# A change to a kernel

A Trainium2 kernel in raw Bass. Each change is traced through the code before it is run; then its result is given, and at the end why.

## The inputs

From the reference program:

~~~python
kernel_name = 'mk_xattn_ffn_d2_seqx_r2_65d3b3'
~~~

The reference program's inputs, by name, type and shape:

~~~text
x: float32 [16, 100, 512]
ctx_1024: float32 [16, 722, 512]
mask_BxS2_bf0: bool [16, 722]
mask_BxS2_bk1: bool [16, 722]
L0_xattn_wq: float32 [512, 512]
L0_xattn_wk: float32 [512, 512]
L0_xattn_wv: float32 [512, 512]
L0_xattn_wo: float32 [512, 512]
L0_xattn_bo: float32 [512]
L0_ffn_norm_w: float32 [512]
L0_ffn_gate_w: float32 [8, 512]
L0_ffn_gate_b: float32 [8]
L0_ffn_mlp1_w: float32 [8, 1024, 512]
L0_ffn_mlp1_b: float32 [8, 1024]
L0_ffn_mlp2_w: float32 [8, 512, 512]
L0_ffn_mlp2_b: float32 [8, 512]
L1_xattn_U_w: float32 [512, 512]
L1_xattn_D_param: float32 [1, 512]
L1_ffn_wg: float32 [512, 8]
L1_ffn_W1: float32 [8, 512, 2048]
L1_ffn_b1: float32 [8, 2048]
L1_ffn_W2: float32 [8, 2048, 512]
L1_ffn_b2: float32 [8, 512]
~~~

## The kernel

This version passes the check below. Parts that the changes do not touch are left out, as marked.

~~~python
from contextlib import ExitStack
import numpy as np
import concourse.bass as bass
from concourse import mybir
F32 = mybir.dt.float32
F32R = mybir.dt.float32r
I32 = mybir.dt.int32
U8 = mybir.dt.uint8
ALU = mybir.AluOpType
ACT = mybir.ActivationFunctionType
AX = mybir.AxisListType
P = 128
BATCH, Q, D = 16, 100, 512
# ... lines 14 to 17 left out
DC = D // P
HEADS, HD = 16, 32
HPC = P // HD
TOKENS = BATCH * Q
GROUPS = 4
GT = TOKENS // GROUPS
BPG = BATCH // GROUPS
E = 8
INNER0 = 512
F1 = 2048
BLK = 256
# ... lines 29 to 43 left out
        self.eng, self.sem, self.value = eng, sem, 0
# ... lines 45 to 48 left out
class Scope(ExitStack):
# ... lines 50 to 57 left out
    def sb(self, name, shape, dt=F32):
        return self.enter_context(self.nc.sbuf_tensor(f"{self.stage}_{name}", shape, dt))
    def ps(self, name, shape, dt=F32):
        return self.enter_context(self.nc.psum_tensor(f"{self.stage}_{name}", shape, dt))
    def sem(self, name):
        self.signals.append(self.nc.alloc_semaphore(f"{self.stage}_{name}"))
        return self.signals[-1]
    def sems(self, name, n):
        return [self.sem(f"{name}{i}") for i in range(n)]
def load_constants(nc, io, k):
    with Scope(nc, "const") as s:
# ... lines 69 to 71 left out
        with nc.Block() as block:
# ... lines 73 to 77 left out
            def _(pool):
                step = Chain(pool, pool_made)
                step(pool.memset(k.ident[:, :], 1.0))
                step(pool.affine_select(out=k.ident[:, :], in_=k.ident[:, :], compare_op=ALU.is_equal, fill=0.0,
# ... lines 82 to 95 left out
def layer_norm_stats(dve, step, x, tmp, stats_done, x_loaded=None):
    for g in range(GROUPS):
        if x_loaded is not None:
            dve.wait_ge(x_loaded[g], 16)
        with dve.Fori(g * BPG, (g + 1) * BPG) as b:
            dve.bn_stats(tmp.stats[:, bass.ds(b, 1), :].rearrange("p a s -> p (a s)"),
                         x[:, bass.ds(b, 1), :].rearrange("p a d -> p (a d)")).then_inc(stats_done, 1)
# ... lines 103 to 105 left out
    step(dve.tensor_tensor(tmp.mean[:, :], even_mean, odd_mean, ALU.add))
# ... lines 107 to 109 left out
    step(dve.tensor_tensor(tmp.var[:, :], even_m2, odd_m2, ALU.add))
    step(dve.tensor_scalar(tmp.var[:, :], tmp.var[:, :], 1.0 / D, None, ALU.mult))
    step(dve.scalar_tensor_tensor(tmp.var[:, :], tmp.a[:, :], 0.25, tmp.var[:, :], ALU.mult, ALU.add))
def inverse_root(dve, step, act_ready, act_done, act_count, root, value, inv, tmp):
# ... lines 114 to 118 left out
    step(dve.tensor_scalar(tmp[:, :], tmp[:, :], -0.5, 1.5, ALU.mult, ALU.add))
# ... lines 120 to 130 left out
        self.mul2 = s.sb("mul2", [Q, BATCH])
def times(pe, out, left, right, first, last):
    (lh, ll), (rh, rl) = left, right
    pe.matmul(out, lh, rh, start=first, stop=False)
    pe.matmul(out, lh, rl, start=False, stop=False)
    return pe.matmul(out, ll, rh, start=False, stop=last)
def high(act, dst, src, func=ACT.Copy):
    return act.activation(dst, src, func)
def low(eng, dst, src, upper):
    return eng.tensor_tensor(dst, src, upper.bitcast(F32), ALU.subtract)
def wait(eng, sem, value):
    if not (isinstance(value, int) and value <= 0):
        eng.wait_ge(sem, value)
def norm_and_project(nc, io, k, name, weight, w_parts, out, steps, source=None):
    with Scope(nc, name) as s:
        n = NormBuffers(s)
        w = s.sb("w", [P, DC, D])
# ... lines 148 to 154 stand in the diff
        x_loaded = s.sems("x_loaded", GROUPS)
        stats_done, own = s.sem("stats_done"), s.sem("own")
        root_ask, root_done = s.sem("root_ask"), s.sem("root_done")
        norm_done, turn_done = s.sem("norm_done"), s.sem("turn_done")
# ... lines 159 to 165 stand in the diff
                if source is not None:
                    for g in range(GROUPS):
# ... lines 168 to 182 stand in the diff
                dve.sem_inc(turned_free, 2)
                layer_norm_stats(dve, step, k.x, n, stats_done, x_loaded if source is not None else None)
                step(dve.tensor_scalar(n.value[:, :], n.var[:, :], LN_EPS, None, ALU.add))
                inverse_root(dve, step, root_ask, root_done, 1, n.root, n.value, n.inv, n.a)
                def normalise(b, half):
                    dve.wait_ge(turn_done, b + 1)
                    dve.tensor_scalar(rows[:, half, :], row(k.x, b), n.mean[:, bass.ds(b, 1)],
                                      n.inv[:, bass.ds(b, 1)], ALU.subtract, ALU.mult).then_inc(norm_done, 1)
                def lower_rows(b, half):
                    dve.wait_ge(rows_h_ready, b + 1)
# ... lines 193 to 263 stand in the diff
                        for c in range(DC):
                            cols, at = slice(m * P, (m + 1) * P), bass.ds(g * GT, GT)
# ... lines 266 to 271 stand in the diff
    SIDES = ((0, KEYS // 2 + 1), (KEYS // 2 + 1, KEYS // 2 - 1))
    N = SIDES[0][1]
    TRIPLE = 3 * HD
    K_CHUNKS = 2 * DC
    CHUNKS = K_CHUNKS + KTILES
    FIRST = 2
    assert CHUNKS + FIRST <= HEADS
    PER = CHUNKS + 1
    PAIR = 2 * HPC
    order = [("k", 0, 0), ("k", 1, 0), ("k", 0, 1), ("k", 1, 1)] + [("v", t, 0) for t in range(KTILES)] + \
            [("k", 2, 0), ("k", 3, 0), ("k", 2, 1), ("k", 3, 1)]
    side_free = [12, 14]
    pair_made = [4, 14]
    pair_packed = [max(made, (i + 1) * PAIR - FIRST - 1) for i, made in enumerate(pair_made)]
    PARTS = (0, 1, 0), (0, 0, 1)
    with Scope(nc, "xattn0") as s:
        wk, wv = ([s.sb(f"{n}{i}", [P, DC, D], F32R) for i in range(2)] for n in ("wk", "wv"))
# ... lines 289 to 305 left out
        turned = s.ps("turned", [P, 2, D])
        heads_out = s.ps("heads_out", [P, D])
        proj = s.ps("proj", [P, D])
        wk_loaded, wv_loaded, wo_loaded, w_h_ready, w_l_ready = (
            s.sem("wk_loaded"), s.sem("wv_loaded"), s.sem("wo_loaded"), s.sem("w_h_ready"), s.sem("w_l_ready"))
        ctx_loaded, ctx_h_ready, ctx_l_ready = s.sem("ctx_loaded"), s.sem("ctx_h_ready"), s.sem("ctx_l_ready")
        proj_done, bank_free, k_h_ready = s.sem("proj_done"), s.sem("bank_free"), s.sem("k_h_ready")
        packed, q_loaded = s.sems("packed", 2), s.sems("q_loaded", 2)
        scores_done, max_ready = s.sem("scores_done"), s.sem("max_ready")
        exp_done, inv_done, probs_ready = s.sem("exp_done"), s.sem("inv_done"), s.sem("probs_ready")
        turn_done, probs_t_ready, values_done = s.sem("turn_done"), s.sem("probs_t_ready"), s.sem("values_done")
        out_t_ready, prepared_psum = s.sem("out_t_ready"), s.sem("prepared_psum")
        x_loaded, x_stored = s.sems("x_loaded", 2), s.sems("x_stored", 2)
        bo_added, x_added = s.sem("bo_added"), s.sem("x_added")
# ... lines 320 to 332 left out
        with nc.Block() as block:
            @block.sync
            def _(sp):
                def load_ctx(b):
                    sp.dma_start(ctx_t[:, :, :], io["ctx_t"][bass.ds(b, 1)].rearrange("a p c n -> p (a c) n"))\
                      .then_inc(ctx_loaded, 16)
                def load_q(b, half):
                    for group, part in enumerate(PARTS[0]):
                        for j in range(HPC):
                            dst = q_pack[group * HD:(group + 1) * HD, half, :, :].bitcast(F32)\
                                .rearrange("p (m j) q -> p j m q", j=HPC)[:, j, :, :]
                            sp.dma_start(dst, io["q_parts"][part, j * HD:(j + 1) * HD, :, bass.ds(b * Q, Q)])\
                              .then_inc(q_loaded[half], 16)
                def pack(pair):
                    for j in range(HPC):
                        for group, part in enumerate(PARTS[1]):
                            dst = k_pack[group * HD:(group + 1) * HD, pair * PAIR:(pair + 1) * PAIR, :].bitcast(F32)\
                                .rearrange("p (m j) n -> p j m n", j=HPC)[:, j, :, :]
                            sp.dma_start(dst, keys[part][j * HD:(j + 1) * HD, :, :].bitcast(F32))\
                              .then_inc(packed[pair], 16)
                def load_x(b, half):
                    sp.dma_start(x[:, half, :], row(io["x"], b)).then_inc(x_loaded[half], 16)
# ... lines 355 to 376 left out
                def batch(b, i, half, more, after):
# ... lines 378 to 380 left out
                    if more:
# ... lines 382 to 386 left out
                    sp.wait_ge(x_added, b + 1)
                    sp.dma_start(row(io["x1"], b), x[:, half, :]).then_inc(x_stored[half], 16)
# ... lines 389 to 400 left out
            def _(pool):
                def split_side(b, side):
                    pool.wait_ge(ctx_h_ready, 2 * b + (side + 1))
                    at = side_keys(side)
                    low(pool, ctx_l[:, :, at], ctx_t[:, :, at], ctx_h[:, :, at]).then_inc(ctx_l_ready, 1)
                def add_bo(i, half):
                    pool.wait_ge(x_loaded[half], 16 * i + 16)
                    pool.tensor_tensor(x[:, half, :], x[:, half, :], bo[:, :], ALU.add).then_inc(bo_added, 1)
# ... lines 409 to 422 left out
            def _(pe):
                def make_chunk(n, c, half):
# ... lines 425 to 430 left out
                    if kind == "k":
                        w = SIDES[side][1]
                        for d in range(DC):
                            mm = times(pe, out[:, 0:w], [part[:, d, m * P:(m + 1) * P] for part in wk],
                                       [part[:, d, side_keys(side)] for part in (ctx_h, ctx_l)], d == 0, d == DC - 1)
                    else:
                        w = P if m < KTILES - 1 else KLAST
                        for d in range(DC):
                            mm = times(pe, out[0:w, :], [part[:, d, m * P:m * P + w] for part in (ctx_h, ctx_l)],
                                       [part[:, d, :] for part in wv], d == 0, d == DC - 1)
                    mm.then_inc(proj_done, 1)
# ... lines 442 to 446 left out
                def turn(g, h):
                    pe.wait_ge(probs_ready, g + 1)
                    pe.wait_ge(probs_t_ready, g + 1)
                    for t in range(KTILES):
                        n = P if t < KTILES - 1 else KLAST
                        mm = pe.transpose(turned[0:n, t // 3, t % 3 * Q:(t % 3 + 1) * Q],
                                          probs[:, h % 2, t * P:t * P + n], k.ident[0:Q, 0:Q])
                    mm.then_inc(turn_done, 1)
                def times_values(g, h, half):
                    pe.wait_ge(probs_t_ready, g + 2)
                    m, j = divmod(h, HPC)
                    for t in range(KTILES):
                        n = P if t < KTILES - 1 else KLAST
                        mm = pe.matmul(heads_out[HD * j:HD * (j + 1), m * Q:(m + 1) * Q],
                                       vals[0:n, half, t, h * HD:(h + 1) * HD], probs_t[0:n, h % 2, t, :],
                                       start=(t == 0), stop=(t == KTILES - 1), tile_position=(0, HD * j))
                    mm.then_inc(values_done, 1)
                def project_out(b, n):
                    pe.wait_ge(out_t_ready, b + 2)
                    pe.wait_ge(bank_free, n + 1)
                    for c in range(DC):
                        mm = pe.matmul(proj[0:Q, :], out_t[:, c, :], wo[:, c, :], start=(c == 0), stop=(c == DC - 1))
                    mm.then_inc(proj_done, 1)
# ... lines 470 to 504 left out
                pe.sem_inc(turn_done, 2)
                pe.sem_inc(values_done, 2)
                pe.wait_ge(prepared_psum, 2)
                pe.wait_ge(w_l_ready, 1)
                pe.wait_ge(ctx_l_ready, 1)
                for c in range(CHUNKS):
                    if c == 2:
                        pe.wait_ge(ctx_l_ready, 2)
                    if c == K_CHUNKS // 2:
                        pe.wait_ge(w_l_ready, 2)
# ... lines 515 to 530 left out
            def _(act):
                def take_chunk(n, c, b_k, half):
# ... lines 533 to 544 left out
                    else:
                        w = P if m < KTILES - 1 else KLAST
                        act.activation(vals[0:w, half, m, :], proj[0:w, :], ACT.Copy).then_inc(bank_free, 1)
                def exponentials(g, h):
                    act.wait_ge(max_ready, g + 1)
                    act.wait_ge(turn_done, g + 1)
# ... lines 551 to 553 left out
                def copy_turned(g, h):
                    act.wait_ge(turn_done, g + 3)
                    act.wait_ge(values_done, g + 1)
                    act.activation(probs_t[:, h % 2, :, :].rearrange("p (s t) q -> p s (t q)", s=2),
                                   turned[:, :, 0:3 * Q], ACT.Copy).then_inc(probs_t_ready, 1)
                def split_side(b, side):
                    act.wait_ge(ctx_loaded, 16 * b + 16)
                    at = side_keys(side)
                    high(act, ctx_h[:, :, at], ctx_t[:, :, at]).then_inc(ctx_h_ready, 1)
# ... lines 563 to 581 left out
                high(act, wk[0][:, :, :], vals[:, 0, 0:DC, :]).then_inc(w_h_ready, 1)
# ... lines 583 to 585 left out
                high(act, wv[0][:, :, :], vals[:, 1, 0:DC, :]).then_inc(w_h_ready, 1)
# ... lines 587 to 601 left out
            def _(dve):
# ... lines 603 to 613 left out
                def take_chunk(n, c, half):
                    kind, m, side = order[c]
                    if kind == "k":
                        before = n * K_CHUNKS + K_CHUNKS if n is not None else 0
                        dve.wait_ge(k_h_ready, before + (k_index(c) + 1))
                        at = side_keys(side)
                        low(dve, keys[1][:, m % 2, at], bank(n, c)[:, 0:SIDES[side][1]], keys[0][:, m % 2, at])\
# ... lines 621 to 625 left out
                def step(b, h, half, more):
                    g = b * HEADS + h
                    if h <= HEADS - 2 or more:
                        maximum(g + 1, (h + 1) % HEADS)
                    if more and FIRST <= h < FIRST + CHUNKS:
# ... lines 631 to 635 left out
                    if h <= HEADS - 2 or more:
                        divide(g + 1, (h + 1) % HEADS)
                def add_output(b, n, half):
                    dve.wait_ge(proj_done, n + 1)
                    dve.wait_ge(bo_added, b + 1)
                    dve.tensor_tensor(x[:, half, :], proj[0:Q, :], x[:, half, :], ALU.add).then_inc(x_added, 1)
                    dve.wait_ge(x_added, b + 1)
                    dve.sem_inc(bank_free, 1)
                def batch(b, half, more):
                    for h in range(FIRST, HEADS + 1):
                        step(b, h, half, more)
                    if more:
                        step(b + 1, 1, 1 - half, True)
                    add_output(b, index(b, CHUNKS if more else 0), half)
                dve.sem_inc(bank_free, 1)
                dve.sem_inc(probs_t_ready, 1)
                dve.sem_inc(out_t_ready, 1)
                dve.memset(turned[:, :, :], 0.0).then_inc(prepared_psum, 1)
                dve.memset(zeros[:, :], 0.0).then_inc(prepared_psum, 1)
                dve.wait_ge(prepared_psum, 2)
                for i, w in enumerate((wk, wv)):
                    dve.wait_ge(w_h_ready, i + 1)
                    low(dve, w[1][:, :, :], vals[:, i, 0:DC, :], w[0][:, :, :]).then_inc(w_l_ready, 1)
                for c in range(CHUNKS):
                    if c == K_CHUNKS // 2:
                        dve.wait_ge(w_l_ready, 2)
# ... lines 662 to 667 left out
                with dve.Fori(0, BATCH // 2 - 1) as i:
# ... lines 669 to 672 left out
def norm_and_route(nc, io, k, name, h_all, logits, gate, rms, source=None):
    with Scope(nc, name) as s:
        n = NormBuffers(s)
        w = s.sb("w", [P, DC, E])
        rows = s.sb("rows", [Q, 2, D])
        h = s.sb("h", [Q, 2, D]) if rms else rows
        weight = s.sb("weight", [Q, D])
        rows_t = s.sb("rows_t", [P, 2, DC, Q])
        turned = s.ps("turned", [P, 2, D])
        acc = s.ps("acc", [P, 2, D])
        w_loaded, stats_done, own = s.sem("w_loaded"), s.sem("stats_done"), s.sem("own")
        root_ask, root_done = s.sem("root_ask"), s.sem("root_done")
        norm_done, h_done, turn_done = s.sem("norm_done"), s.sem("h_done"), s.sem("turn_done")
        turned_out, logits_done, logits_out, kept = (
            s.sem("turned_out"), s.sem("logits_done"), s.sem("logits_out"), s.sem("kept"))
        x_added = s.sem("x_added")
        x_loaded = s.sems("x_loaded", GROUPS)
        with nc.Block() as block:
            @block.sync
            def _(sp):
                if source is not None:
                    for g in range(GROUPS):
                        at = slice(g * BPG, (g + 1) * BPG)
                        sp.dma_start(k.x[:, at, :], source[:, at, :]).then_inc(x_loaded[g], 16)
                sp.dma_start(w[:, :, :], io[gate]).then_inc(w_loaded, 16)
                sp.dma_start(weight[:, :], io["norm_w"].partition_broadcast(Q)).then_inc(w_loaded, 16)
            @block.vector
            def _(dve):
                step = Chain(dve, own)
                layer_norm_stats(dve, step, k.x, n, stats_done, x_loaded if source is not None else None)
                step(dve.tensor_scalar(n.value[:, :], n.var[:, :], LN_EPS, None, ALU.add))
                inverse_root(dve, step, root_ask, root_done, 1, n.root, n.value, n.inv, n.a)
                if rms:
                    step(dve.tensor_tensor(n.a[:, :], n.inv[:, :], n.inv[:, :], ALU.mult))
                    step(dve.tensor_tensor(n.value[:, :], n.a[:, :], n.var[:, :], ALU.mult))
                    step(dve.tensor_scalar(n.value[:, :], n.value[:, :], RMS_EPS, None, ALU.add))
                    inverse_root(dve, step, root_ask, root_done, 2, n.root, n.value, n.inv2, n.a)
                dve.wait_ge(w_loaded, 32)
                dve.sem_inc(logits_out, 2)
                def take_logits(b, half):
                    dve.wait_ge(logits_done, b + 3)
                    dve.tensor_copy(logits[:, bass.ds(b, 1), :].rearrange("p a e -> p (a e)"),
                                    acc[0:Q, half, 0:E]).then_inc(logits_out, 1)
                with dve.Fori(0, BATCH // 2) as i:
# ... lines 717 to 726 stand in the diff
                    for half in range(2):
                        take_logits(2 * i + half, half)
# ... lines 729 to 747 stand in the diff
                act.activation(n.root[:, :], n.value[:, :], ACT.Sqrt).then_inc(root_done, 1)
                if rms:
# ... lines 750 to 763 stand in the diff
                pe.sem_inc(logits_done, 2)
                pe.wait_ge(w_loaded, 32)
                def turn(b, half):
                    pe.wait_ge(h_done if rms else norm_done, b + 1)
                    pe.wait_ge(turned_out, b + 1)
                    for c in range(DC):
                        mm = pe.transpose(turned[:, half, c * Q:(c + 1) * Q], h[:, half, c * P:(c + 1) * P],
                                          k.ident[0:Q, 0:Q])
                    mm.then_inc(turn_done, 1)
                def dot_gate(b, half):
                    pe.wait_ge(turned_out, b + 3)
                    pe.wait_ge(logits_out, b + 1)
                    for c in range(DC):
                        mm = pe.matmul(acc[0:Q, half, 0:E], rows_t[:, half, c, :], w[:, c, :],
                                       start=(c == 0), stop=(c == DC - 1))
                    mm.then_inc(logits_done, 1)
                with pe.Fori(0, BATCH // 2) as i:
                    for half in range(2):
                        turn(2 * i + half, half)
# ... lines 783 to 797 left out
def route(nc, io, k, r, name, top, bias):
    with Scope(nc, name) as s:
# ... lines 800 to 821 left out
        with nc.Block() as block:
# ... lines 823 to 846 left out
            def _(dve):
                step = Chain(dve, own)
                if bias is not None:
                    dve.wait_ge(loaded, 16)
                    step(dve.tensor_tensor(r.logits[:, :, :], r.logits[:, :, :], between(gate_bias[:, :], BATCH), ALU.add))
# ... lines 852 to 855 left out
                for i in range(top):
                    step(dve.tensor_reduce(peak[i][:, :], left[:, :, :], AX.X, ALU.max))
                    step(dve.tensor_tensor(same[:, :, :], left[:, :, :], along(peak[i][:, :], E), ALU.is_equal))
                    step(dve.tensor_scalar(t[:, :, :], same[:, :, :], -float(E), float(E), ALU.mult, ALU.add))
                    step(dve.tensor_tensor(same[:, :, :], same[:, :, :], experts, ALU.mult))
                    step(dve.tensor_tensor(t[:, :, :], t[:, :, :], same[:, :, :], ALU.add))
# ... lines 862 to 864 left out
                    if i + 1 < top:
                        step(dve.scalar_tensor_tensor(left[:, :, :], r.hot[i][:, :, :], LOWEST, left[:, :, :],
                                                      ALU.mult, ALU.add))
                if top == 2:
                    step(dve.tensor_tensor(both[:, :, :], r.hot[0][:, :, :], r.hot[1][:, :, :], ALU.add))
# ... lines 870 to 933 left out
def send_rows(nc, r, h_all, slots, name, top):
    with Scope(nc, name) as s:
        sent = s.sem("sent")
        with nc.Block() as block:
            @block.gpsimd
            def _(pool):
                for b in range(BATCH):
                    for i in range(top):
                        pool.indirect_dma_start(slots, bass.IndirectOffsetOnAxis(ap=r.send[i][:, b:b + 1], axis=0),
                                                h_all[:, b, :], None).then_inc(sent, 16)
                pool.wait_ge(sent, 16 * BATCH * top)
def gather_outputs(nc, io, k, r, name, top, outputs, out_bias, out):
    with Scope(nc, name) as s:
# ... lines 947 to 949 left out
        turned = s.ps("turned", [P, 2, D])
        biased = s.ps("biased", [P, 2, D])
        loaded, fetched = s.sem("loaded"), s.sems("fetched", 2)
        turn_done, share_ready, bias_done = s.sem("turn_done"), s.sem("share_ready"), s.sem("bias_done")
        added, own, stored = s.sem("added"), s.sem("own"), s.sem("stored")
        with nc.Block() as block:
# ... lines 956 to 972 left out
            def _(pe):
                pe.wait_ge(loaded, 16)
                for b in range(BATCH):
                    pe.wait_ge(share_ready, b + 1)
                    pe.transpose(turned[0:E, b % 2, 0:Q], r.share[:, b, :], k.ident[0:Q, 0:Q]).then_inc(turn_done, 1)
# ... lines 978 to 982 left out
            def _(act):
                act.sem_inc(share_ready, 2)
                for b in range(BATCH):
                    act.wait_ge(turn_done, b + 1)
                    if b >= 2:
                        act.wait_ge(bias_done, b - 1)
                    act.activation(share_t[:, b % 2, :], turned[0:E, b % 2, 0:Q], ACT.Copy).then_inc(share_ready, 1)
            @block.vector
            def _(dve):
                step = Chain(dve, own)
                dve.sem_inc(added, 2)
# ... lines 994 to 1005 left out
def second_attention(nc, io, k, wu):
    SIDES = ((0, KEYS // 2 + 1), (KEYS // 2 + 1, KEYS // 2 - 1))
# ... lines 1008 to 1011 left out
    with Scope(nc, "xattn1") as s:
# ... lines 1013 to 1026 left out
        turned = s.ps("turned", [P, 2, D])
        mixed = s.ps("mixed", [P, D])
        masks_loaded, ctx_t_loaded, ctx_loaded = s.sem("masks_loaded"), s.sems("ctx_t_loaded", 2), s.sem("ctx_loaded")
# ... lines 1030 to 1032 left out
        up_loaded = s.sems("up_loaded", 2)
        scores_done, own, exp_done = s.sem("scores_done"), s.sem("own"), s.sem("exp_done")
        turn_done, probs_h_ready, probs_l_ready = s.sem("turn_done"), s.sem("probs_h_ready"), s.sem("probs_l_ready")
        peak_done = s.sem("peak_done")
        mixed_done, x_added, prepared = s.sem("mixed_done"), s.sem("x_added"), s.sem("prepared")
# ... lines 1038 to 1049 left out
        with nc.Block() as block:
            @block.sync
            def _(sp):
# ... lines 1053 to 1056 left out
                def load(b):
                    wait(sp, ctx_l_ready, b)
                    rows = io["ctx"][bass.ds(b, 1)].rearrange("a n d -> (a n) d")
                    sp.dma_start(ctx[:, 0:KTILES - 1, :],
                                 rows[0:KEYS - KLAST, :].rearrange("(t p) d -> p t d", p=P)).then_inc(ctx_loaded, 16)
                    sp.dma_start(ctx[0:KLAST, KTILES - 1, :], rows[KEYS - KLAST:KEYS, :]).then_inc(ctx_loaded, 16)
# ... lines 1063 to 1083 left out
            def _(pe):
                def step(b, half, now, next_, after):
                    for c in range(CHUNKS if next_ else 0):
# ... lines 1087 to 1090 left out
                        for d in range(DC):
                            mm = times(pe, hid[:, c % 2, 0:SIDES[side][1]], [w[:, d, m * P:(m + 1) * P] for w in wu],
                                       (ctx_t_h[:, d, keys], ctx_t_l[:, d, keys]), d == 0, d == DC - 1)
                        mm.then_inc(uq_done, 1)
                        if c == TURN_AFTER and now:
                            turn(b)
                    if now:
# ... lines 1098 to 1101 left out
                        wait(pe, x_added, b)
                        for t in range(KTILES):
                            n = P if t < KTILES - 1 else KLAST
                            mm = times(pe, mixed[0:Q, :], (probs_h[0:n, t, :], probs_l[0:n, t, :]),
                                       (ctx_h[0:n, t, :], ctx_l[0:n, t, :]), t == 0, t == KTILES - 1)
                        mm.then_inc(mixed_done, 1)
                    if next_:
# ... lines 1109 to 1111 left out
                        for side, (at, n) in enumerate(SIDES):
                            for d in range(DC):
                                mm = times(pe, scores[0:Q, side, 0:n], [part[:, 1 - half, d, :] for part in up],
                                           (uq_h[:, d, at:at + n], uq_l[:, d, at:at + n]), d == 0, d == DC - 1)
                        mm.then_inc(scores_done, 1)
                def turn(b):
                    pe.wait_ge(exp_done, b + 1)
                    wait(pe, probs_l_ready, b)
                    for t in range(KTILES):
                        n = P if t < KTILES - 1 else KLAST
                        mm = pe.transpose(turned[0:n, t // 3, t % 3 * Q:(t % 3 + 1) * Q],
                                          probs[:, t * P:t * P + n], k.ident[0:Q, 0:Q])
                    mm.then_inc(turn_done, 1)
# ... lines 1125 to 1127 left out
            def _(pool):
                def step(b, half, now, next_, after):
# ... lines 1130 to 1132 left out
                    low(pool, ctx_l[:, :, :], ctx[:, :, :], ctx_h[:, :, :]).then_inc(ctx_l_ready, 1)
# ... lines 1134 to 1142 left out
            def _(act):
# ... lines 1144 to 1146 left out
                def step(b, half, now, next_, after):
                    for c in range(CHUNKS if next_ else 0):
                        side, m, keys = chunk(c)
                        act.wait_ge(uq_done, CHUNKS * b + (CHUNKS + c + 1))
                        high(act, uq_h[:, m, keys], hid[:, c % 2, 0:SIDES[side][1]], ACT.Relu).then_inc(uq_h_ready, 1)
# ... lines 1152 to 1160 left out
                    if next_:
                        wait(act, mixed_done, b + 1)
                        act.wait_ge(ctx_loaded, 32 * b + 64)
                        high(act, ctx_h[:, :, :], ctx[:, :, :]).then_inc(ctx_h_ready, 1)
# ... lines 1165 to 1168 left out
                def upper_probs(b):
                    act.wait_ge(turn_done, b + 1)
# ... lines 1171 to 1177 left out
            def _(dve):
# ... lines 1179 to 1186 left out
                def step(b, half, now, next_, after):
# ... lines 1188 to 1197 left out
                    if now:
# ... lines 1199 to 1202 left out
                        dve.scalar_tensor_tensor(row(k.x, b), mixed[0:Q, :], inv_total[:, :], row(k.x, b),
                                                 ALU.mult, ALU.add).then_inc(x_added, 1)
                    if next_:
                        dve.tensor_scalar(hide[:, :], row(masks, b + 1), LOWEST, None, ALU.mult).then_inc(own, 1)
# ... lines 1207 to 1225 left out
def experts(nc, io, ident, name, blocks, gated, block_expert):
# ... lines 1227 to 1235 left out
    with Scope(nc, name) as s:
# ... lines 1237 to 1240 left out
        rows = s.sb("rows", [P, 2, D])
        rows_h, rows_l = (s.sb(n, [P, DC, BLK], F32R) for n in ("rows_h", "rows_l"))
# ... lines 1243 to 1248 left out
        turned = s.ps("turned", [P, DC, BLK])
# ... lines 1250 to 1252 left out
        chunk_done, turn_done = s.sem("chunk_done"), s.sem("turn_done")
        rows_h_ready, rows_l_ready = s.sem("rows_h_ready"), s.sem("rows_l_ready")
# ... lines 1255 to 1268 left out
        with nc.Block() as block:
# ... lines 1270 to 1287 left out
            def _(pe):
                def turn(j):
                    pe.wait_ge(rows_loaded, 32 * j + 32)
                    pe.wait_ge(rows_l_ready, j + 1)
                    for t in range(2):
                        for d in range(DC):
                            mm = pe.transpose(turned[:, d, t * P:(t + 1) * P], rows[:, t, d * P:(d + 1) * P],
                                              ident[:, :])
                    mm.then_inc(turn_done, 1)
                def block_of(j, last):
                    pe.wait_ge(rows_l_ready, j + 2)
                    for c in range(PAIRS):
# ... lines 1300 to 1302 left out
                        for side in range(2):
                            for d in range(DC):
                                mm = times(pe, hidden[:, c % 4, side, :], (w_h[:, side, d, :], w_l[:, side, d, :]),
# ... lines 1306 to 1310 left out
                    for o in range(OUTS):
# ... lines 1312 to 1315 left out
                        for t in range(2):
                            for side in range(2):
                                f, cols = 2 * o + side, slice(t * P, (t + 1) * P)
                                mm = times(pe, out[:, t, :], (act_h[:, f, cols], act_l[:, f, cols]),
# ... lines 1320 to 1389 left out
            def _(dve):
# ... lines 1391 to 1396 left out
                def lower_act(j, c):
                    if gated:
                        whole, upper_part, part = act_f[:, c % 2, 0:BLK], act_h[:, c, :], act_l[:, c, :]
                    else:
                        whole = act_f[:, c % 2, :]
                        upper_part, part = (a[:, 2 * c:2 * c + 2, :].rearrange("p s n -> p (s n)") for a in (act_h, act_l))
# ... lines 1403 to 1451 left out
def build(nc, io, stop=99):
    with ExitStack() as whole:
        def sb(name, shape, dt=F32):
            return whole.enter_context(nc.sbuf_tensor(name, shape, dt))
        k = Keep()
        k.ident = sb("ident", [P, P])
        k.ones = sb("ones", [P, P])
        k.before = sb("before", [P, P])
# ... lines 1460 to 1471 left out
        if stop > 1:
            with Scope(nc, "ffn0") as s:
                r = Routing(s, TOP0)
                with Scope(nc, "ffn0h") as sh:
                    h_all = sh.sb("h_all", [Q, BATCH, D])
# ... lines 1477 to 1488 left out
        if stop > 3:
            with Scope(nc, "ffn1") as s:
                r = Routing(s, 1)
                with Scope(nc, "ffn1h") as sh:
                    h_all = sh.sb("h_all", [Q, BATCH, D])
# ... lines 1494 to 1510 left out
def lay_out(a):
    def turn(w):
        return w.T.reshape(-1, P, w.shape[0]).transpose(1, 0, 2)
# ... lines 1514 to 1539 left out
def kernel(**inputs):
# ... lines 1541 to 1544 left out
    io = {n[3:]: nc.dram_tensor(n, v.shape, mybir.dt.from_np(v.dtype), kind="ExternalInput").ap() for n, v in arrays.items()}
    io.update(scratch(nc))
    io["out"] = nc.dram_tensor("out", [BATCH, Q, D], F32, kind="ExternalOutput").ap()
# ... lines 1548 to 1550 left out
~~~

## The check

Each version is built for the chip and then run in the instruction-level simulator with its race detector on. The run must end, and the outputs must be finite and agree with the reference within bounds. A version can fail by a data race, a semaphore race, a deadlock, NaN or inf, wrong values, a read of memory that it has not written, or a refusal by the build. The simulator fills memory that was never written with NaN and refuses most reads of bytes that still belong to an earlier tile.

## Change 1, to the kernel above

~~~diff
--- before.py
+++ after.py
@@ -148,7 +148,7 @@
         rows = s.sb("rows", [Q, 2, D])
         rows_h, rows_l = (s.sb(name_, [P, DC, TOKENS], F32R) for name_ in ("rows_h", "rows_l"))
         whole = s.sb("whole", [P, 2, GT])
-        parts = [s.sb(name_, [P, 2, DC, GT], F32R) for name_ in ("part_h", "part_l")]
+        parts = [s.sb(name_, [P, DC, TOKENS], F32R) for name_ in ("part_h", "part_l")]
         turned = s.ps("turned", [P, 2, D])
         acc = s.ps("acc", [P, DC, D])
         w_loaded, w_h_ready, w_l_ready = s.sem("w_loaded"), s.sem("w_h_ready"), s.sem("w_l_ready")
@@ -159,7 +159,7 @@
         rows_h_ready, turned_free = s.sem("rows_h_ready"), s.sem("turned_free")
         proj_done, acc_free = s.sem("proj_done"), s.sem("acc_free")
         part_h_ready, part_l_ready = s.sem("part_h_ready"), s.sem("part_l_ready")
-        out_stored = s.sems("out_stored", 2)
+        out_stored = s.sem("out_stored")
         with nc.Block() as block:
             @block.sync
             def _(sp):
@@ -168,15 +168,12 @@
                         at = slice(g * BPG, (g + 1) * BPG)
                         sp.dma_start(k.x[:, at, :], source[:, at, :]).then_inc(x_loaded[g], 16)
                 sp.dma_start(w[:, :, :], io[weight]).then_inc(w_loaded, 16)
-                with sp.Fori(0, GROUPS // 2) as i:
-                    for half in range(2):
-                        g = 2 * i + half
-                        sp.wait_ge(part_l_ready, g * DC + DC)
-                        for part in range(2):
-                            sp.dma_start(out[part, :, :, bass.ds(g * GT, GT)],
-                                         parts[part][:, half, :, :].bitcast(F32)).then_inc(out_stored[half], 16)
-                for half in range(2):
-                    sp.wait_ge(out_stored[half], 32 * (GROUPS // 2) + 32)
+                with sp.Fori(0, GROUPS) as g:
+                    sp.wait_ge(part_l_ready, g * DC + DC)
+                    for part in range(2):
+                        sp.dma_start(out[part, :, :, bass.ds(g * GT, GT)],
+                                     parts[part][:, :, bass.ds(g * GT, GT)].bitcast(F32)).then_inc(out_stored, 16)
+                sp.wait_ge(out_stored, 32 * GROUPS)
             @block.vector
             def _(dve):
                 step = Chain(dve, own)
@@ -193,71 +190,67 @@
                     at = bass.ds(b * Q, Q)
                     low(dve, rows_l[:, :, at], turned[:, half, 0:DC * Q].rearrange("p (c q) -> p c q", c=DC),
                         rows_h[:, :, at]).then_inc(turned_free, 1)
-                normalise(0, 0)
-                normalise(1, 1)
-                with dve.Fori(0, BATCH // 2 - 1) as i:
-                    for half in range(2):
-                        lower_rows(2 * i + half, half)
-                        normalise(2 * i + (half + 2), half)
-                for half in range(2):
-                    lower_rows(BATCH - 2 + half, half)
                 dve.wait_ge(w_h_ready, 1)
                 low(dve, w_parts[1][:, :, :], w[:, :, :], w_parts[0][:, :, :]).then_inc(w_l_ready, 1)
+                for b in range(BPG):
+                    normalise(b, b % 2)
+                    if b:
+                        lower_rows(b - 1, (b - 1) % 2)
+                lower_rows(BPG - 1, (BPG - 1) % 2)
                 dve.sem_inc(acc_free, DC)
+                dve.sem_inc(part_l_ready, 2)
                 def take(g, m):
                     dve.wait_ge(proj_done, g * DC + (m + 1))
+                    dve.wait_ge(part_l_ready, g * DC + (m + 1))
                     steps(dve, whole[:, m % 2, :], acc[:, m, 0:GT], m).then_inc(acc_free, 1)
-                def lower_out(g, m, half):
+                def lower_out(g, m):
                     dve.wait_ge(part_h_ready, g * DC + (m + 1))
-                    low(dve, parts[1][:, half, m, :], whole[:, m % 2, :], parts[0][:, half, m, :])\
-                        .then_inc(part_l_ready, 1)
-                with dve.Fori(0, GROUPS // 2) as i:
-                    for half in range(2):
-                        g = 2 * i + half
-                        take(g, 0)
-                        for m in range(1, DC):
-                            if m > 1:
-                                dve.wait_ge(part_l_ready, g * DC + (m - 1))
-                            take(g, m)
-                            lower_out(g, m - 1, half)
-                        lower_out(g, DC - 1, half)
-                        dve.wait_ge(part_l_ready, g * DC + DC)
+                    at = bass.ds(g * GT, GT)
+                    low(dve, parts[1][:, m, at], whole[:, m % 2, :], parts[0][:, m, at]).then_inc(part_l_ready, 1)
+                def group(g, more):
+                    for m in range(DC):
+                        b = (g + 1) * BPG + m
+                        if more:
+                            normalise(b, m % 2)
+                        take(g, m)
+                        if more:
+                            lower_rows(b, m % 2)
+                        lower_out(g, m)
+                with dve.Fori(0, GROUPS - 1) as g:
+                    group(g, True)
+                group(GROUPS - 1, False)
                 dve.wait_ge(acc_free, DC + GROUPS * DC)
             @block.scalar
             def _(act):
+                def upper_rows(b, half):
+                    act.wait_ge(turn_done, b + 3)
+                    high(act, rows_h[:, :, bass.ds(b * Q, Q)],
+                         turned[:, half, 0:DC * Q].rearrange("p (c q) -> p c q", c=DC)).then_inc(rows_h_ready, 1)
+                def group(g, more):
+                    for m in range(DC):
+                        act.wait_ge(acc_free, DC + g * DC + (m + 1))
+                        high(act, parts[0][:, m, bass.ds(g * GT, GT)], whole[:, m % 2, :]).then_inc(part_h_ready, 1)
+                        if more:
+                            upper_rows((g + 1) * BPG + m, m % 2)
+                act.wait_ge(w_loaded, 16)
+                high(act, w_parts[0][:, :, :], w[:, :, :]).then_inc(w_h_ready, 1)
                 act.wait_ge(root_ask, 1)
                 act.activation(n.root[:, :], n.value[:, :], ACT.Sqrt).then_inc(root_done, 1)
-                act.wait_ge(w_loaded, 16)
-                high(act, w_parts[0][:, :, :], w[:, :, :]).then_inc(w_h_ready, 1)
-                with act.Fori(0, BATCH // 2) as i:
-                    for half in range(2):
-                        b = 2 * i + half
-                        act.wait_ge(turn_done, b + 3)
-                        high(act, rows_h[:, :, bass.ds(b * Q, Q)],
-                             turned[:, half, 0:DC * Q].rearrange("p (c q) -> p c q", c=DC)).then_inc(rows_h_ready, 1)
-                for half in range(2):
-                    act.sem_inc(out_stored[half], 32)
-                with act.Fori(0, GROUPS // 2) as i:
-                    for half in range(2):
-                        g = 2 * i + half
-                        act.wait_ge(out_stored[half], 32 * i + 32)
-                        for m in range(DC):
-                            act.wait_ge(acc_free, DC + g * DC + (m + 1))
-                            high(act, parts[0][:, half, m, :], whole[:, m % 2, :]).then_inc(part_h_ready, 1)
+                for b in range(BPG):
+                    upper_rows(b, b % 2)
+                with act.Fori(0, GROUPS - 1) as g:
+                    group(g, True)
+                group(GROUPS - 1, False)
             @block.tensor
             def _(pe):
-                pe.sem_inc(turn_done, 2)
-                with pe.Fori(0, BATCH // 2) as i:
-                    for half in range(2):
-                        b = 2 * i + half
-                        pe.wait_ge(norm_done, b + 1)
-                        pe.wait_ge(turned_free, b + 1)
-                        for c in range(DC):
-                            mm = pe.transpose(turned[:, half, c * Q:(c + 1) * Q],
-                                              rows[:, half, c * P:(c + 1) * P], k.ident[0:Q, 0:Q])
-                        mm.then_inc(turn_done, 1)
-                pe.wait_ge(w_l_ready, 1)
-                with pe.Fori(0, GROUPS) as g:
+                def turn(b, half):
+                    pe.wait_ge(norm_done, b + 1)
+                    pe.wait_ge(turned_free, b + 1)
+                    for c in range(DC):
+                        mm = pe.transpose(turned[:, half, c * Q:(c + 1) * Q],
+                                          rows[:, half, c * P:(c + 1) * P], k.ident[0:Q, 0:Q])
+                    mm.then_inc(turn_done, 1)
+                def group(g, more):
                     pe.wait_ge(turned_free, 2 + BPG + g * BPG)
                     for m in range(DC):
                         pe.wait_ge(acc_free, g * DC + (m + 1))
@@ -266,6 +259,15 @@
                             mm = times(pe, acc[:, m, 0:GT], [part[:, c, cols] for part in w_parts],
                                        (rows_h[:, c, at], rows_l[:, c, at]), c == 0, c == DC - 1)
                         mm.then_inc(proj_done, 1)
+                        if more:
+                            turn((g + 1) * BPG + m, m % 2)
+                pe.sem_inc(turn_done, 2)
+                for b in range(BPG):
+                    turn(b, b % 2)
+                pe.wait_ge(w_l_ready, 1)
+                with pe.Fori(0, GROUPS - 1) as g:
+                    group(g, True)
+                group(GROUPS - 1, False)
 def row(t, b):
     return t[:, bass.ds(b, 1), :].rearrange("p a d -> p (a d)")
 def first_attention(nc, io, k):
@@ -717,10 +719,11 @@
                     for half in range(2):
                         b = 2 * i + half
                         dve.wait_ge(turn_done, b + 1)
-                        dve.wait_ge(kept, b + 1)
+                        dve.wait_ge(x_added if rms else kept, b + 1)
                         dve.tensor_scalar(rows[:, half, :], row(k.x, b), n.mean[:, bass.ds(b, 1)],
                                           n.inv[:, bass.ds(b, 1)], ALU.subtract, ALU.mult).then_inc(norm_done, 1)
                         if rms:
+                            dve.wait_ge(kept, b + 1)
                             dve.wait_ge(norm_done, b + 1)
                             dve.scalar_tensor_tensor(h[:, half, :], rows[:, half, :], n.inv2[:, bass.ds(b, 1)],
                                                      weight[:, :], ALU.mult, ALU.mult).then_inc(h_done, 1)
@@ -729,19 +732,15 @@
                 dve.wait_ge(logits_out, 2 + BATCH)
             @block.gpsimd
             def _(pool):
-                pool.sem_inc(kept, 2)
+                if not rms:
+                    return
+                pool.sem_inc(x_added, 2)
                 with pool.Fori(0, BATCH // 2) as i:
                     for half in range(2):
                         b = 2 * i + half
-                        if rms:
-                            pool.wait_ge(norm_done, b + 1)
-                            pool.tensor_tensor(row(k.x, b), row(k.x, b), rows[:, half, :], ALU.add).then_inc(x_added, 1)
-                            pool.wait_ge(x_added, b + 1)
-                            pool.wait_ge(h_done, b + 1)
-                        else:
-                            pool.wait_ge(norm_done, b + 1)
-                        pool.tensor_copy(row(h_all, b), h[:, half, :]).then_inc(kept, 1)
-                pool.wait_ge(kept, 2 + BATCH)
+                        pool.wait_ge(norm_done, b + 1)
+                        pool.tensor_tensor(row(k.x, b), row(k.x, b), rows[:, half, :], ALU.add).then_inc(x_added, 1)
+                pool.wait_ge(x_added, 2 + BATCH)
             @block.scalar
             def _(act):
                 act.wait_ge(root_ask, 1)
@@ -750,14 +749,18 @@
                     act.wait_ge(root_ask, 2)
                     act.activation(n.root[:, :], n.value[:, :], ACT.Sqrt).then_inc(root_done, 1)
                 act.sem_inc(turned_out, 2)
+                act.sem_inc(kept, 2)
                 with act.Fori(0, BATCH // 2) as i:
                     for half in range(2):
                         b = 2 * i + half
+                        act.wait_ge(h_done if rms else norm_done, b + 1)
+                        act.activation(row(h_all, b), h[:, half, :], ACT.Copy).then_inc(kept, 1)
                         act.wait_ge(turn_done, b + 3)
                         act.wait_ge(logits_done, b + 1)
                         act.activation(rows_t[:, half, :, :],
                                        turned[:, half, 0:DC * Q].rearrange("p (c q) -> p c q", c=DC),
                                        ACT.Copy).then_inc(turned_out, 1)
+                act.wait_ge(kept, 2 + BATCH)
             @block.tensor
             def _(pe):
                 pe.sem_inc(turn_done, 2)
~~~

### Trace

1. The hunks, in order.
 - `parts` goes from `[P, 2, DC, GT]` to `[P, DC, TOKENS]`. `out_stored` goes from two semaphores to one.
 - SP: the store loop runs over four groups. It waits on `part_l_ready`, reads both `parts`, and ends on `32 * GROUPS`.
 - DVE: weights are lowered first, then four batches of rows, then `group`, which mixes `normalise`, `take`, `lower_rows` and `lower_out`. New line: `dve.sem_inc(part_l_ready, 2)`.
 - ACT: the weight split moves before the root, and `upper_rows` moves into `group`. The waits on `out_stored` are gone.
 - PE: `turn` moves into `group`, touching the two `turned` banks and four `acc` banks.
 - `norm_and_route`: DVE's wait for `rows` becomes `x_added` when `rms`, with a `kept` wait before `h` is written. Pool keeps only the residual add, and ACT now copies `h` to `h_all`.

2. Shapes and space. P = 128, DC = 4, GT = 400, TOKENS = 1600, BPG = 4. Each `parts` buffer goes from 12800 to 25600 bytes per partition, 25600 more in all. Printed neighbours are `rows_h`/`rows_l` 51200, `w` 8192, `rows` 4096, `whole` 3200 and the `parts` pair 51200. With `k.x` near 32768 and two weight parts at 16384, that is 167040 of about 212992 usable (208 KiB, as the Trainium skill's SBUF page gives it). Other residents are left out, so the full total cannot be formed. What is visible leaves about 45 KB.

3. `turned` and `rows` in the new order. `normalise(b)` waits `turn_done >= b + 1`. With two initial counts, that is turn b-2, the last reader of `rows[:, half]`. `turn(b)` waits `turned_free >= b + 1`, which is `lower_rows(b-2)`, and that itself followed `upper_rows(b-2)`. The halves are 2 KiB each, hence separate banks. At b = 0 and 1 the initial counts suffice. At b = 15 the waits are 16, met by batch 13. This closes.

4. Can the interleaved engines block? For g = 0, m = 0:
 - PE waits `turned_free >= 6`, met by lowering batches 0 to 3. It multiplies, then turns batch 4.
 - DVE normalises batch 4, takes (0,0) and waits for `rows_h_ready`.
 - ACT waits `acc_free >= 5`, met by that take, writes `parts[0]`, then uppers batch 4.
 - DVE lowers batch 4, then lowers (0,0).
 PE's turn of batch 4 needs only `norm_done >= 5`, given before the take. At g = 2, m = 3, the same chain uses batch 15. At g = 3, `more` is False and no row work remains. No cycle appears.

5. `acc`: PE waits `acc_free >= g * DC + (m + 1)`. For g = 1, m = 0 this is 5: the initial 4 plus take (0,0), which freed bank 0. For g = 3, m = 3 it is 16: 4 plus twelve takes, ending with (2,3). This closes.

6. `whole[:, m % 2, :]`: `take` now waits `part_l_ready >= g * DC + (m + 1)`. Put k = 4g + m. The new `dve.sem_inc(part_l_ready, 2)` gives an offset of 2, so k + 1 is met once k - 1 lowerings are complete, (k-2) included. That lowering was the last reader of the slot, and ACT's read came before it through `part_h_ready`. k = 0 needs 1 and k = 1 needs 2, both met by the offset. k = 15 needs 16: 2 + 14, so lowering 13 is done. The slot reuse is right with the offset.

7. Does the other waiter on that semaphore allow for the offset? SP has `sp.wait_ge(part_l_ready, g * DC + DC)`. For g = 0 it asks for 4. The count is 2 after the `sem_inc`, 3 after lowering (0,0), and 4 after (0,1). SP is released with m = 2 and m = 3 still outstanding. It then issues `sp.dma_start(out[part, :, :, bass.ds(g * GT, GT)], parts[part][:, :, bass.ds(g * GT, GT)]...)`, which covers all four values of m in both parts. Having the group finished would need 6.

8. Could another wait hold SP back? Its loop contains only that wait, and the `w` load precedes it without ordering against later compute. At g = 1 it asks for 8, met by 2 + 6 lowerings: (0,0) to (0,3), (1,0), (1,1). At g = 3 it asks for 16, met by 14 lowerings, with (3,2) and (3,3) open. Every group is released two lowerings early.

9. Which accesses are then unordered? `low(dve, parts[1][:, m, at], ...)` for m = 2 and 3 writes columns the DMA reads. ACT's `high(act, parts[0][:, m, ...])` for m = 3 needs take (g,3), which DVE issues after `lower_out(g, 2)`. It too is not before SP's release. For `m` = 2, ACT's write needs `take(g, 2)`, which DVE issues after `lower_out(g, 1)`, so ACT's write of `parts[0][:, 2]` is also not implied by SP's count. The removed ACT wait on `out_stored` gives no order in the other direction, so writers do not wait for the DMA. DMA reads and engine writes of the same SBUF bytes have no order between them.

10. In time, is the race real? DVE completes `lower_out(0,1)`, then must normalise batch 6, take (0,2), wait for ACT and lower batch 6 before `lower_out(0,2)`. The DMA may therefore read columns for m = 2 and 3 that no one has yet written in this scope, or catch them mid-write. Stale or NaN values could reach `out`, but the conflicting access itself comes earlier than any output comparison.

11. `out_stored`: each group adds two times 16, so `32 * GROUPS` = 128 is the full count. The final wait is only on the total, so partial counts, which the Trainium skill's DMA page warns about, are not used. This closes.

12. `norm_and_route`, `rms` case. `normalise` at b waits `x_added >= b + 1`: with offset 2, Pool's add b-2, a reader of `rows[:, half]`, is done. DVE's own read of `rows` for `h` at b-2 is covered by `turn_done >= b + 1`, since PE's turn b-2 waited for `h_done`. Before `h` is rewritten, `kept >= b + 1` covers ACT's copy b-2, and `turn_done` covers PE. Pool's write of `row(k.x, b)` follows `norm_done >= b + 1`.

13. Without `rms`, `h` is `rows` and DVE waits `kept`, now raised by ACT, offset 2 included. Pool returns with no work, and nobody then waits on `x_added`. ACT's copy b needs `h_done` or `norm_done` b, and its next wait needs PE's turn b, which needs the same signal. The copy is SBUF to SBUF on ACT, a legal place. The end wait `kept >= 18` is met by 2 + 16.

14. The finding is step 7: the offset of 2 serves `take` but SP's threshold was kept without it. It is independent of schedule, since no wait orders the last two lowerings before the DMA. The route changes hold. Unwritten data in the same read is a rival symptom, but the unordered read and write pair on `parts` is what the race detector should meet first. The forecast is a data race in `norm_and_project`.

Verdict before the run: it fails with a data race (chance of passing: 3 in 100).

### Result

The version read memory that it had not written, or went out of bounds.

~~~text
RuntimeError: Attempt to read data for sbuf tensor queries_part_h (id: 30) accessed memory that's partially uninitialized
~~~

## Trying a fix

Step 7 found this fault: SP's threshold `g * DC + DC` ignores the 2 from `dve.sem_inc(part_l_ready, 2)`. The message's `queries_part_h` is `parts[0]`, read before `m` = 2 and 3 are written. SP needs 6 for group 0; `take` keeps its offset.

~~~diff
--- before.py
+++ after.py
@@ -170,5 +170,5 @@
                 sp.dma_start(w[:, :, :], io[weight]).then_inc(w_loaded, 16)
                 with sp.Fori(0, GROUPS) as g:
-                    sp.wait_ge(part_l_ready, g * DC + DC)
+                    sp.wait_ge(part_l_ready, g * DC + (DC + 2))
                     for part in range(2):
                         sp.dma_start(out[part, :, :, bass.ds(g * GT, GT)],
~~~

SP now waits for 6, 10, 14 and 18, that is the offset plus 4, 8, 12 and 16 lowerings. Each lowering follows ACT's write through `part_h_ready`, so both parts are complete. The last threshold equals the final count, and no engine waits for a store inside the loops, so no deadlock follows. Space is unchanged. The remaining risk is a fault hidden in the interleaved groups or the `norm_and_route` hunks, which the stopped run may not have reached. Chance of passing: 88 in 100.

The patched version passed the check.

The patched version passed the check; it was not run on a chip. The run confirms that with SP waiting for 6, 10, 14 and 18 the stores read only written columns, and the check met no second fault behind the first. It tests no hunk alone. The patch cures the fault and gives up nothing of the change: the only order it adds is the one the stores need.

## Why change 1 failed

A wait must count the semaphore's initial increments as well as the events that it stands for. The rule follows from the code: `dve.sem_inc(part_l_ready, 2)` raises the count that SP reads, not only the count that `take` reads. In the earlier passing kernel `part_l_ready` had no initial increment, so `g * DC + DC` meant the whole group. A chip could be harmed too (not run): nothing orders the stores after the last writes, and stale columns sent to `out` are never stored again.

The trace in hindsight. Steps 7 to 9 found the cause; step 14 chose the wrong symptom. It says the "unordered read and write pair on `parts` is what the race detector should meet first", without comparing the times of the two events.

Step 10 already listed the work left on DVE after `lower_out(0,1)`, while SP has only its DMA to issue. `parts` now has separate columns for each group, so group 0's columns have no earlier writer in this scope. The read can thus come before any write, and the simulator refuses an unwritten read. With the old two-slot `parts`, groups 2 and 3 would have found older data there; here no group does.

Step 4 says PE's turn of batch 4 "needs only `norm_done >= 5`". `turn` also waits `turned_free >= 5`, already met by PE's earlier wait for 6, so its conclusion holds, as the pass of the patched version bears out.

To carry over. When a semaphore gains an initial increment for one waiter, recompute every other wait on it. If a released reader covers a buffer written once, compare its release with the first write: an unwritten read may be reported before a race.
